# A change to a kernel

A Trainium2 kernel in Tile for eight cores. Each change is traced through the code before it is run; then its result is given, and at the end why.

## The inputs

From the reference program:

~~~python
kernel_name = 'mk_conv_preact_d2_conv_nhwc768_r2_94e408'
~~~

The reference program's inputs, by name, type and shape, before any split over the cores:

~~~text
x: bfloat16 [4, 32, 32, 384]
L0_conv_in_proj_w: bfloat16 [384, 384]
L0_conv_conv_w: bfloat16 [192, 1, 3, 3]
L0_conv_conv_b: bfloat16 [192]
L0_conv_x_proj_w: bfloat16 [4, 56, 192]
L0_conv_dt_projs_w: bfloat16 [4, 192, 24]
L0_conv_dt_projs_b: bfloat16 [4, 192]
L0_conv_A_logs: bfloat16 [768, 16]
L0_conv_Ds: bfloat16 [768]
L0_conv_out_norm_g: bfloat16 [192]
L0_conv_out_norm_b: bfloat16 [192]
L0_conv_out_proj_w: bfloat16 [384, 192]
L1_conv_w_qkv: bfloat16 [384, 1152]
L1_conv_b_qkv: bfloat16 [1152]
L1_conv_w_proj: bfloat16 [384, 384]
L1_conv_b_proj: bfloat16 [384]
L1_conv_rel_pos_h: bfloat16 [95, 32]
L1_conv_rel_pos_w: bfloat16 [95, 32]
~~~

## The kernel

This version passes the check below. Parts that the changes do not touch are left out, as marked.

~~~python
import ml_dtypes
import numpy as np
import concourse.bass as bass
import concourse.tile as tile
from concourse import mybir
from concourse.libnrt import PhysicalAddress, logical_to_physical_core_id
from concourse.replica_groups import get_dma_mask_from_physical
F32 = mybir.dt.float32
BF = mybir.dt.bfloat16
AF = mybir.ActivationFunctionType
ALU = mybir.AluOpType
AX = mybir.AxisListType
# ... lines 13 to 20 left out
def _np_consts():
# ... lines 22 to 48 left out
    c["ropeq"] = np.stack([co, si], 1).astype(bf)
    c["ropek"] = np.stack([co * sc, si * sc], 1).astype(bf)
# ... lines 51 to 59 left out
def kernel(tc, ins, outs):
    nc = tc.nc
    out = outs[0]
    V, S, G, T, Y = nc.vector, nc.scalar, nc.gpsimd, nc.tensor, nc.sync
# ... lines 64 to 66 left out
    other = (pid + 1) % 2
    from contextlib import ExitStack
    with ExitStack() as es:
        P = es.enter_context(tc.tile_pool(name="pers", bufs=1))
        W = es.enter_context(tc.tile_pool(name="work", bufs=2))
# ... lines 72 to 76 left out
        def big(name):
            return PS.tile([128, 1024], F32, name=name, tag="big", bufs=2)
        def small(name):
            return PS.tile([128, 512], F32, name=name, tag="small", bufs=3)
        def opst(name):
            return PS.tile([128, 512], F32, name=name, tag="ops", bufs=1)
        def mm(o, l, r, start=True, stop=True):
            return T.matmul(o, l, r, start=start, stop=stop)
        xtok = A.tile([128, 8, 384], BF, name="xtok")
        xv = ins["x"][0].rearrange("h w c -> (h w) c").rearrange("(i p) c -> p i c", p=128)
        for i in range(4):
            Y.dma_start(out=xtok[:, 2 * i:2 * i + 2, :], in_=xv[:, 2 * i:2 * i + 2, :])
        ident = P.tile([128, 128], BF, name="ident")
        S.dma_start(out=ident[:], in_=consts["ident"][:])
        grp = P.tile([128, 3, 32], F32, name="grp")
        S.dma_start(out=grp[:], in_=consts["grp"][:])
        grpt = P.tile([32, 384], F32, name="grpt")
        S.dma_start(out=grpt[:], in_=consts["grpt"][:])
# ... lines 95 to 105 left out
        def vec_load(q, nm):
            for s, hv in hs:
                Y.dma_start(out=vecs[:, q, s:s + 1], in_=ins[nm].rearrange("(d o) -> d o", o=1)[bass.ds(hv * 96, 96), :])
        for s, hv in hs:
            Y.dma_start(out=w1[:, s, :, :], in_=wi[bass.ds(hv, 1), :, :, :])
        for s, hv in hs:
            Y.dma_start(out=cw[:, s, :], in_=cwv[bass.ds(hv * 96, 96), :])
        dtw = A.tile([96, 4, 24], BF, name="dtw")
        Y.dma_start(out=dtw[:], in_=ins["L0_conv_dt_projs_w"].rearrange("k d r -> d k r"))
        for s, hv in hs:
            Y.dma_start(out=xpd[:, s, :, :], in_=ins["L0_conv_x_proj_w"].rearrange("k c d -> c k d")[0:24, :, bass.ds(hv * 96, 96)])
        for s, hv in hs:
            Y.dma_start(out=xpw[:, :, s, :], in_=xpv[:, :, bass.ds(hv * 96, 96)])
        vec_load(0, "L0_conv_conv_b")
        dtb = A.tile([96, 4], BF, name="dtb")
        Y.dma_start(out=dtb[:], in_=ins["L0_conv_dt_projs_b"].rearrange("k d -> d k"))
        alog = A.tile([12, 4, 128], BF, name="alog")
        av = ins["L0_conv_A_logs"].rearrange("r n -> (r n)").rearrange("(k h j p) -> h j k p", k=4, h=2, j=12)
        Y.dma_start(out=alog[:], in_=av[bass.ds(half, 1), :, :, :])
        dsk = A.tile([96, 4], BF, name="dsk")
        dsv = ins["L0_conv_Ds"].rearrange("(k d) -> d k", k=4)
        Y.dma_start(out=dsk[:], in_=dsv[bass.ds(half * 96, 96), :])
        for s, hv in hs:
            Y.dma_start(out=wo[:, :, s, :], in_=wov[:, :, bass.ds(hv * 96, 96)])
        sel = P.tile([128, 184], BF, name="sel")
# ... lines 131 to 137 stand in the diff
            m2 = W.tile([128, 3, 1], F32, name="m2")
            V.tensor_tensor(m2[:], mv[:, :, 0:1], mv[:, :, 0:1], ALU.mult)
            V.tensor_tensor(mv[:, :, 1:2], mv[:, :, 1:2], m2[:], ALU.add)
# ... lines 141 to 146 stand in the diff
            V.scalar_tensor_tensor(gs[:, 3:4], gs[:, 1:2], 1e-5, gs[:, 2:3], ALU.add, ALU.subtract)
            G.tensor_tensor(gs[:, 1:2], gs[:, 3:4], mhalf[0:32, 0:1], ALU.pow)
            V.scalar_tensor_tensor(gs[:, 2:3], gs[:, 0:1], -1.0, gs[:, 1:2], ALU.mult, ALU.mult)
# ... lines 150 to 155 stand in the diff
        xT = P.tile([128, 3, 1024], BF, name="xT")
        bs0 = W.tile([128, 3, 2, 6], F32, name="bs")
        for n in range(2):
            for c in range(3):
                pt = small("xps")
                for i in range(4):
                    mm(pt[:, i * 128:(i + 1) * 128], xtok[:, 4 * n + i, c * 128:(c + 1) * 128], ident[:])
                V.bn_stats(bs0[:, c, n, :], pt[:])
                S.copy(xT[:, c, n * 512:(n + 1) * 512], pt[:])
        H2 = (slice(0, 512), slice(512, 1024))
        xn = A.tile([128, 3, 1024], BF, name="xn")
        def warm(n, src):
            for _ in range(n):
                pt = small("warm")
                mm(pt[:], ident[:], src)
        rs0 = group_stats(bs0)
        w1T = A.tile([128, 3, 2, 2, 96], BF, name="w1T")
        for c in range(3):
            pt = small("w1t")
            for g in range(4):
                mm(pt[:, g * 96:(g + 1) * 96], w1[:, g // 2, g % 2, c * 128:(c + 1) * 128], ident[0:96, 0:96])
            S.copy(w1T[:, c, :, :, :], pt[:, 0:384].rearrange("p (a b c) -> p a b c", a=2, b=2))
        dg = A.tile([96, 2, 9, 96], BF, name="dg")
        for s in range(2):
            G.tensor_tensor(dg[:, s, :, :], ident[0:96, 0:96].unsqueeze(1).broadcast_to([96, 9, 96]),
                            cw[:, s, :].unsqueeze(2).broadcast_to([96, 9, 96]), ALU.mult)
        dtT = A.tile([24, 4, 96], BF, name="dtT")
        pt = small("dtt")
        for k in range(4):
            mm(pt[0:24, k * 96:(k + 1) * 96], dtw[:, k, :], ident[0:96, 0:96])
        S.copy(dtT[:], pt[0:24, 0:384].rearrange("p (k d) -> p k d", k=4))
        MT = A.tile([96, 2, 4, 96], BF, name="MT")
        for s in range(2):
            pt = small("mt")
            for k in range(4):
                mm(pt[0:96, k * 96:(k + 1) * 96], xpd[:, s, k, :], dtT[:, k, :])
            S.copy(MT[:, s, :, :], pt[0:96, 0:384].rearrange("p (k d) -> p k d", k=4))
        xpB = C.tile([96, 2, 4, 8, 16], BF, name="xpB")
        xpC = C.tile([96, 2, 4, 8, 16], BF, name="xpC")
        for s in range(2):
            pt = small("xpt")
            for q in range(2):
                mm(pt[0:96, q * 112:(q + 1) * 112], xpw[:, q, s, :], ident[0:112, 0:112])
            pv = pt[0:96, 0:224].rearrange("p (k c) -> p k c", k=4)
            S.copy(xpB[:, s, :, :, :], pv[:, :, 24:40].unsqueeze(2).broadcast_to([96, 4, 8, 16]))
            S.copy(xpC[:, s, :, :, :], pv[:, :, 40:56].unsqueeze(2).broadcast_to([96, 4, 8, 16]))
        Acol = C.tile([128, 48], F32, name="Acol")
        pt = small("alt")
        for k in range(4):
            mm(pt[:, 12 * k:12 * k + 12], alog[:, k, :], ident[0:12, 0:12])
        V.tensor_scalar(Acol[:], pt[:, 0:48], 80.0, None, ALU.min)
        dsum = A.tile([96, 1], F32, name="dsum")
        V.tensor_reduce(dsum[:], dsk[:], AX.X, ALU.add)
        dsd = C.tile([96, 96], BF, name="dsd")
        V.tensor_scalar(dsd[:], ident[0:96, 0:96], dsum[:, 0:1], None, ALU.mult)
        warm(8, xT[:, 2, H2[1]])
        for n in range(2):
            for i in range(3):
                V.tensor_scalar(xn[:, i, H2[n]], xT[:, i, H2[n]], rs0[:, i, 0:1], rs0[:, i, 1:2], ALU.mult, ALU.add)
        woT = P.tile([96, 2, 384], BF, name="woT")
        pad = A.tile([96, 2, 34, 34], BF, name="pad")
        G.memset(pad[:], 0.0)
        xc = C.tile([96, 2, 1024], BF, name="xc")
        xcc = C.tile([96, 2, 1024], BF, name="xcc")
        gsz = P.tile([96, 2, 1024], BF, name="gsz")
        bsz = P.tile([96, 2, 1024], BF, name="bsz")
# ... lines 222 to 224 left out
        def in_proj(s, g, n):
            pt = small(f"ip{g}")
            for c in range(3):
                mm(pt[0:96, :], w1T[:, c, s, g, :], xn[:, c, H2[n]], start=(c == 0), stop=(c == 2))
            return pt
        def bc_rep(k, which, p, eng):
            src = xc if k % 2 == 0 else xcc
            wt, store = ((xpB, Br), (xpC, Cr))[which]
            if p == 0 and k % 2 == 0:
                store[k // 2] = C.tile([128, 2, 2, 512], BF, name="BC"[which] + "r", bufs=2)
            pt = opst(f"bc{k}")
            for s in range(2):
                mm(pt[:], wt[:, s, k, :, :].rearrange("p a b -> p (a b)"), src[:, s, p::2], start=(s == 0), stop=(s == 1))
            if eng is S:
                S.copy(store[k // 2][:, k % 2, p, :], pt[:])
            else:
                V.tensor_copy(store[k // 2][:, k % 2, p, :], pt[:])
        with tc.manual_schedule(engines={mybir.EngineType.Activation}):
            for s in range(2):
                for n in range(2):
# ... lines 245 to 249 left out
                    else:
                        S.copy(dst, sv)
            for s in range(2):
                for n in range(2):
                    pt = small(f"cv{s}")
# ... lines 255 to 257 left out
                    S.activation(xc[:, s, H2[n]], pt[0:96, :], AF.Silu, bias=vecs[:, 0, s:s + 1])
                V.tensor_copy(xcc[:, s, :].rearrange("p (w h) -> p w h", w=32), xc[:, s, :].rearrange("p (h w) -> p w h", w=32))
            for k in range(4):
                src = xc if k % 2 == 0 else xcc
                pt = big(f"dt{k}")
                for p in range(2):
                    for s in range(2):
                        mm(pt[0:96, H2[p]], MT[:, s, k, :], src[:, s, p::2], start=(s == 0), stop=(s == 1))
                S.activation(delta[:, k, :], pt[0:96, :], AF.Softplus, bias=dtb[:, k:k + 1])
                (V if k < 2 else G).tensor_tensor(du[:, k, :].rearrange("p (t m) -> p t m", t=2), delta[:, k, :].rearrange("p (t m) -> p t m", t=2),
                                                   src[:, 0, :].rearrange("p (m t) -> p t m", t=2), ALU.mult)
                if k == 1:
                    for w in range(2):
                        for kk in range(2):
                            for p in range(2):
                                bc_rep(kk, w, p, V)
            S.activation(Acol[:], Acol[:], AF.Exp)
            V.tensor_scalar(Acol[:], Acol[:], -1.0, None, ALU.mult)
        for s in range(2):
            for n in range(2):
                pt = in_proj(s, 1, n)
                V.tensor_copy(gsz[:, s, H2[n]], pt[0:96, :])
        wq = P.tile([128, 3, 1152], BF, name="wq")
        bq = P.tile([128, 2, 6], BF, name="bq")
        wp = P.tile([128, 3, 384], BF, name="wp")
        ropeq = P.tile([128, 2, 512], BF, name="ropeq")
        ropek = P.tile([128, 2, 1024], BF, name="ropek")
        kext = P.tile([128, 12, 1024], BF, name="kext")
        relp = P.tile([64, 2, 4, 32], BF, name="relp")
        bvc = P.tile([128, 3], BF, name="bvc")
        bpr = P.tile([1, 384], BF, name="bpr")
        qext = P.tile([128, 12, 512], BF, name="qext")
        wqs = P.tile([128, 3, 768], BF, name="wqs")
        cen = P.tile([96, 2, 96], BF, name="cen")
        def const_loads():
            D = Y.dma_start
            bqv = ins["L1_conv_b_qkv"]
            vec_load(1, "L0_conv_out_norm_g")
            vec_load(2, "L0_conv_out_norm_b")
            yield
            D(out=cen[:], in_=consts["cen"][:])
            D(out=wp[:], in_=ins["L1_conv_w_proj"].rearrange("(i p) m -> p i m", p=128))
            yield
            for i in range(3):
                D(out=wq[:, i, :], in_=ins["L1_conv_w_qkv"][i * 128:(i + 1) * 128, :])
                yield
            D(out=bq[:, 0, :], in_=bqv[0:768].rearrange("(i p) -> p i", p=128))
            for two in range(2):
                D(out=bq[two:128:2, 1, :], in_=bqv[0:768].rearrange("(i p t) -> t p i", p=64, t=2)[1 - two])
            yield
            D(out=bvc[:], in_=bqv[768:1152].rearrange("(i p) -> p i", p=128))
            D(out=bpr[:], in_=ins["L1_conv_b_proj"].rearrange("(o c) -> o c", o=1))
            yield
            for r in range(4):
                D(out=relp[0:47, 0, r, :], in_=ins["L1_conv_rel_pos_h"][bass.ds(half * 16, 47), :])
                D(out=relp[0:63, 1, r, :], in_=ins["L1_conv_rel_pos_w"][0:63, :])
                if r % 2:
                    yield
            D(out=ropeq[:], in_=consts["ropeq"][:, :, bass.ds(half * 512, 512)])
            yield
            for a in range(2):
                D(out=ropek[:, a, :], in_=consts["ropek"][:, a, :])
                yield
            for hd in range(12):
                D(out=kext[:, hd, :], in_=consts["kstat"][hd % 4])
                yield
                if hd % 2:
                    D(out=qext[:, hd - 1, :], in_=consts["zero"][:])
                    D(out=qext[:, hd, :], in_=consts["zero"][:])
                    yield
        one1 = P.tile([1, 128], BF, name="one1")
        G.memset(one1[:], 1.0)
        onec = P.tile([96, 1], BF, name="onec")
        G.memset(onec[:], 1.0)
        bpv = P.tile([1, 384], BF, name="bpv")
        rt = P.tile([128, 128], BF, name="rt")
        def side_work():
            for s in range(2):
                pt = opst("wot")
                for i in range(3):
# ... lines 338 to 369 stand in the diff
        hb = [C.tile([128, 2, 514], BF, name=f"hb{i}") for i in range(3)]
        for t_ in hb:
            G.memset(t_[:, :, 0:1], 0.0)
            G.memset(t_[:, :, 513:514], 0.0)
        one16 = C.tile([16, 96], BF, name="one16")
        G.memset(one16[:], 1.0)
        yps = big("yps")
        for p in range(2):
            mm(yps[0:96, H2[p]], dsd[:], xc[:, 0, p::2], start=True, stop=False)
        nil = C.tile([16, 512], BF, name="nil")
        G.memset(nil[:], 0.0)
        def y_acc(k, p, lhs, rhs, stop=False):
            if k % 2 == 0:
                mm(yps[0:96, H2[p]], lhs, rhs, start=False, stop=stop)
                return
            rv = rhs.rearrange("p (a b h) -> p b h a", a=16, b=2)
            yv = yps[0:96, :].rearrange("p (b h q a) -> p b q h a", b=2, h=16, q=2)
            for b in range(2):
                mm(yv[:, b, p, :, :], lhs, rv[:, b, :, :], start=False, stop=stop)
# ... lines 389 to 395 stand in the diff
        def where(b):
            dr, j = b // 12, b % 12
            F, L = (0, 1) if dr == 0 else (1, 0)
            return dr, j, F, L
        def load(b):
            dr, j, F, L = where(b)
            dtr = WA.tile([128, 2, 1024], BF, name="dtr", bufs=2)
            dur = WA.tile([128, 2, 1024], BF, name="dur", bufs=2)
            r = slice(8 * j, 8 * j + 8)
            for t_, src in ((dtr, delta), (dur, du)):
                Y.dma_start(out=t_[:], in_=src[r, 2 * dr:2 * dr + 2, :].unsqueeze(1).broadcast_to([8, 16, 2, 1024]))
            st[b] = dict(dtr=dtr, dur=dur)
        def decay(b):
            dr, j, F, L = where(b)
            d = st[b]
            ds = big("dsum")
            for t in range(2):
                for p in range(2):
                    mm(ds[:, H2[t]], spread[:, 128 * j:128 * j + 128], delta[:, 2 * dr + t, H2[p]], start=(p == 0), stop=(p == 1))
            a = WA.tile([128, 2, 2, 512], BF, name="a", bufs=3)
            ap = WA.tile([128, 2, 512], F32, name="ap", bufs=3)
            for t in range(2):
                c = 12 * (2 * dr + t) + j
                S.activation(a[:, t, :, :].rearrange("p a b -> p (a b)"), d["dtr"][:, t, :], AF.Exp, scale=Acol[:, c:c + 1])
            for t in range(2):
                c = 12 * (2 * dr + t) + j
                S.activation(ap[:, t, :], ds[:, H2[t]], AF.Exp, scale=Acol[:, c:c + 1])
            d.update(a=a, ap=ap)
        def inject(b):
# ... lines 425 to 428 left out
            for t in range(2):
                (V if b == 0 else G).tensor_tensor(db[:, t, :, :], dv[:, t, :, :], Br[dr][:, t, :, :], ALU.mult)
            d.update(db=db)
        def fold(b):
# ... lines 433 to 435 left out
            V.tensor_tensor(t1[:], d["a"][:, :, L, :], d["db"][:, :, F, :], ALU.mult)
            bps = []
            for t in range(2):
                bp = small("bp")
                mm(bp[:], ident[:], t1[:, t, :], start=True, stop=False)
                mm(bp[:], ident[:], d["db"][:, t, L, :], start=False, stop=True)
                bps.append(bp)
            d["bp"] = bps
        def cross(b):
# ... lines 445 to 447 left out
            V.tensor_tensor(cfa[:], d["a"][:, :, F, :], Cr[dr][:, :, F, :], ALU.mult)
            d["cfa"] = cfa
        def scan(b):
# ... lines 451 to 453 left out
            for t in range(2):
                o, x0, x1_ = h[:, t, 1:513], d["ap"][:, t, :], d["bp"][t][:]
                if dr == 0:
                    V.tensor_tensor_scan(o, x0, x1_, 0.0, ALU.mult, ALU.add)
                else:
                    V.tensor_tensor_scan(o[:, ::-1], x0[:, ::-1], x1_[:, ::-1], 0.0, ALU.mult, ALU.add)
        def emit_y(b):
# ... lines 461 to 463 left out
            pv_ = slice(0, 512) if dr == 0 else slice(2, 514)
            g1 = WA.tile([128, 2, 512], BF, name="g1", bufs=2)
            g2 = WA.tile([128, 2, 512], BF, name="g2", bufs=2)
            V.tensor_tensor(g1[:], h[:, :, 1:513], Cr[dr][:, :, L, :], ALU.mult)
            V.tensor_tensor(g2[:], d["cfa"][:], h[:, :, pv_], ALU.mult)
# ... lines 469 to 474 left out
        def direct_a(k):
            F = k // 2
            cb = WA.tile([16, 512], BF, name="cb", bufs=1)
            V.tensor_tensor(cb[:], Br[k // 2][0:16, k % 2, F, :], Cr[k // 2][0:16, k % 2, F, :], ALU.mult)
            dct[k] = opst("cb_ps")
            mm(dct[k][0:96, :], one16[:], cb[:])
        def direct_b(k):
            F = k // 2
            tm = WA.tile([96, 512], BF, name="tm", bufs=1)
            V.tensor_tensor(tm[:], dct[k][0:96, :], du[:, k, H2[F]], ALU.mult)
            y_acc(k, F, ident[0:96, 0:96], tm[:])
        with tc.manual_schedule(engines={E.Activation, E.DVE, E.PE, E.SP, E.Pool}):
# ... lines 487 to 495 left out
            for b in range(NB):
                if b >= 1:
                    for _ in range(2):
                        next(loads, None)
                if b + 3 < NB:
                    load(b + 3)
                if b + 2 < NB:
                    inject(b + 2)
                if b == 1:
                    for s in range(2):
                        G.tensor_scalar(gcol[:, s:s + 1], vecs[:, 1, s:s + 1], 1.0 / 192, None, ALU.mult)
                        G.tensor_copy(gcol[:, 2 + s:3 + s], vecs[:, 2, s:s + 1])
                scan(b)
                if b + 1 < NB:
                    fold(b + 1)
                    cross(b + 1)
# ... lines 512 to 528 stand in the diff
                pass
            for _ in loads:
                pass
        esW.close()
        esC.close()
        B = es.enter_context(tc.tile_pool(name="pb", bufs=1, reuse_waits="tile"))
# ... lines 535 to 544 stand in the diff
                d = logical_to_physical_core_id(l ^ 1, arm.node_id_4, trn_type="TRN2")
                pa = PhysicalAddress.from_phys(d)
                mask = get_dma_mask_from_physical(arm.pa.phys, d)
                cc.remote_dma(yo[:], yy[:], remote_sem=cc.sems[0], pid=pa.pnc, routing_id=pa.rid, dma_engine_mask=mask)
                cc.wait_inc(cc.sems[0], bin(mask).count("1"), acquire=[yo[:]])
        man = tc.manual_schedule(engines={E.Activation, E.DVE, E.PE, E.Pool})
        man.__enter__()
        bdh = B.tile([128, 16, 4, 32], BF, name="bdh")
        bdw = B.tile([128, 32, 4, 32], BF, name="bdw")
        V.memset(bdh[:], 0.0)
        V.memset(bdw[:], 0.0)
        for hh in range(4):
            r = slice(32 * hh, 32 * hh + 32)
            for dst, n, o, blk in ((bdh, 16, 31, (hh + 1) % 4), (bdw, 32, 64 + 31, (hh + 2) % 4)):
                b = rt[r, o:o + 1]
                V.tensor_copy(dst[r, :, blk, :], bass.AP(b.tensor, b.offset, [b.ap[0], [1, n], [-1, 32]]))
        x1 = B.tile([128, 3, 1024], BF, name="x1")
        x1q = B.tile([128, 3, 512], BF, name="x1q")
        bs1 = W.tile([128, 3, 2, 6], F32, name="bs")
# ... lines 564 to 590 stand in the diff
            for s in range(2):
                V.tensor_tensor(yc[:, s, H2[n]], ycp[n][0:96, H2[s]], gsz[:, s, H2[n]], ALU.mult)
            if n == 0:
                x1_base(0, 0)
            for i in range(4):
                for s in range(2):
                    c0 = n * 512 + i * 128
                    mm(vp[:, 4 * n + i:4 * n + i + 1], sq[:, s, c0:c0 + 128], onec[:], start=(s == 0), stop=(s == 1))
            rstd = W.tile([128, 4], F32, name="rstd")
            V.tensor_scalar(rstd[:], vp[:, 4 * n:4 * n + 4], 1.0 / 192, 1e-5, ALU.mult, ALU.add)
            rb = W.tile([128, 4], BF, name="rstb")
            G.tensor_tensor(rb[:], rstd[:], mhalf[:, 0:4], ALU.pow)
            rstb.append(rb)
            if n == 0:
                x1_base(0, 1)
        x1_base(0, 2)
        rp = big("rp")
# ... lines 608 to 622 stand in the diff
            V.tensor_scalar(x2q[:, i, :], x1[:, i, bass.ds(half * 512, 512)], rs1[:, i, 0:1], rs1[:, i, 1:2], ALU.mult, ALU.add)
        for i in range(3):
            V.tensor_scalar(x2[:, i, H2[0]], x1[:, i, H2[0]], rs1[:, i, 0:1], rs1[:, i, 1:2], ALU.mult, ALU.add)
# ... lines 626 to 703 stand in the diff
            mx = WB.tile([128, 1], BF, name="mx", bufs=6)
            V.tensor_reduce(mx[:], pt[:], AX.X, ALU.max, negate=True)
# ... lines 706 to 752 stand in the diff
                    r = l % 8
                    phys = [logical_to_physical_core_id(l - r + i, arm.node_id_4, trn_type="TRN2") for i in range(8)]
                    if r:
                        pa = PhysicalAddress.from_phys(phys[0])
                        mask = get_dma_mask_from_physical(arm.pa.phys, phys[0])
                        cc.remote_dma(every[c][:, r, :, :], fin[c][:], remote_sem=cc.sems[0], pid=pa.pnc, routing_id=pa.rid, dma_engine_mask=mask)
                    else:
# ... lines 760 to 794 stand in the diff
~~~

## The check

Each version is built for the chip and then run in the instruction-level simulator with its race detector on. The run must end, and the outputs must be finite and agree with the reference within bounds. A version can fail by a data race, a semaphore race, a deadlock, NaN or inf, wrong values, a read of memory that it has not written, or a refusal by the build. The simulator fills memory that was never written with NaN and refuses most reads of bytes that still belong to an earlier tile. Tile gives a tile its slot at its first write; tiles of one tag take their slots in the order in which the code first writes them, while other ready work may be reordered; a deadlock over slots is found when the kernel is built.

## Change 1, to the kernel above

~~~diff
--- before.py
+++ after.py
@@ -131,7 +131,7 @@
         S.dma_start(out=sel[:], in_=consts["sel"][:])
         mhalf = P.tile([128, 8], F32, name="mhalf")
         G.memset(mhalf[:], -0.5)
-        def group_stats(bs):
+        def group_stats(bs, fill=None):
             mv = W.tile([128, 3, 2], F32, name="mv")
             for i in range(3):
                 V.bn_aggr(mv[:, i, :], bs[:, i, :, :])
@@ -141,6 +141,8 @@
             gp = opst("gp")
             for i in range(3):
                 mm(gp[0:32, 0:2], grp[:, i, :], mv[:, i, :], start=(i == 0), stop=(i == 2))
+            if fill is not None:
+                warm(3, fill)
             gs = W.tile([32, 4], F32, name="gs")
             V.tensor_copy(gs[:, 0:2], gp[0:32, 0:2])
             V.tensor_tensor(gs[:, 2:3], gs[:, 0:1], gs[:, 0:1], ALU.mult)
@@ -150,6 +152,8 @@
             gb = opst("gb")
             for i in range(3):
                 mm(gb[:, 2 * i:2 * i + 2], grpt[:, i * 128:(i + 1) * 128], gs[:, 1:3])
+            if fill is not None:
+                warm(2, fill)
             rs = W.tile([128, 3, 2], F32, name="rs")
             V.tensor_copy(rs[:], gb[:, 0:6].rearrange("p (a b) -> p a b", a=3))
             return rs
@@ -338,32 +342,31 @@
                     mm(pt[0:96, i * 128:(i + 1) * 128], wo[:, i, s, :], ident[:])
                 S.copy(woT[:, s, :], pt[0:96, 0:384])
                 yield
-            for s in range(2):
-                S.activation(gsz[:, s, :], gsz[:, s, :], AF.Silu)
-            yield
-            for s in range(2):
-                S.activation(bsz[:, s, :], gsz[:, s, :], AF.Identity, scale=gcol[:, 2 + s:3 + s])
-                yield
-                S.activation(gsz[:, s, :], gsz[:, s, :], AF.Identity, scale=gcol[:, s:s + 1])
-                yield
+            pt = opst("relt")
+            mm(pt[:, 0:47], relp[0:47, 0, :, :].rearrange("p a b -> p (a b)"), ident[0:47, 0:47])
+            mm(pt[:, 64:127], relp[0:63, 1, :, :].rearrange("p a b -> p (a b)"), ident[0:63, 0:63])
+            S.copy(rt[:, 0:47], pt[:, 0:47])
+            S.copy(rt[:, 64:127], pt[:, 64:127])
+            yield
+            pt = opst("bpv_ps")
+            for i in range(3):
+                mm(pt[0:1, 0:384], bvc[:, i:i + 1], wp[:, i, :], start=(i == 0), stop=False)
+            mm(pt[0:1, 0:384], one1[:, 0:1], bpr[:], start=False, stop=True)
+            S.copy(bpv[:], pt[0:1, 0:384])
+            yield
+        def wqs_work():
             for i in range(3):
                 wv = wq[:, i, 0:768].rearrange("p (m t) -> p m t", t=2)
                 ws = wqs[:, i, :].rearrange("p (m t) -> p m t", t=2)
                 S.copy(ws[:, :, 0:1], wv[:, :, 1:2])
                 S.copy(ws[:, :, 1:2], wv[:, :, 0:1])
                 yield
-            pt = opst("relt")
-            mm(pt[:, 0:47], relp[0:47, 0, :, :].rearrange("p a b -> p (a b)"), ident[0:47, 0:47])
-            mm(pt[:, 64:127], relp[0:63, 1, :, :].rearrange("p a b -> p (a b)"), ident[0:63, 0:63])
-            S.copy(rt[:, 0:47], pt[:, 0:47])
-            S.copy(rt[:, 64:127], pt[:, 64:127])
-            yield
-            pt = opst("bpv_ps")
-            for i in range(3):
-                mm(pt[0:1, 0:384], bvc[:, i:i + 1], wp[:, i, :], start=(i == 0), stop=False)
-            mm(pt[0:1, 0:384], one1[:, 0:1], bpr[:], start=False, stop=True)
-            S.copy(bpv[:], pt[0:1, 0:384])
-            yield
+        def gate_work():
+            for s in range(2):
+                S.activation(gsz[:, s, :], gsz[:, s, :], AF.Silu)
+            for s in range(2):
+                S.activation(bsz[:, s, :], gsz[:, s, :], AF.Identity, scale=gcol[:, 2 + s:3 + s])
+                S.activation(gsz[:, s, :], gsz[:, s, :], AF.Identity, scale=gcol[:, s:s + 1])
         gcol = C.tile([96, 4], F32, name="gcol")
         spread = C.tile([96, 1536], BF, name="spread")
         Y.dma_start(out=spread[:], in_=consts["spread"][:])
@@ -389,7 +392,7 @@
         esA.close()
         esW = ExitStack()
         WA = esW.enter_context(tc.tile_pool(name="wa", bufs=2, reuse_waits="tile"))
-        side, loads = side_work(), const_loads()
+        side, wside, loads = side_work(), wqs_work(), const_loads()
         E = mybir.EngineType
         NB = 24
         st = {}
@@ -512,17 +515,17 @@
                 if b + 2 < NB:
                     decay(b + 2)
                 emit_y(b)
-                m, dk = b % 12, 2 * (b // 12)
-                if m in (2, 4):
-                    direct_a(dk + m // 4)
-                elif m in (3, 5):
-                    direct_b(dk + m // 5)
-                elif b in (1, 6, 7, 8):
-                    i = max(0, b - 5)
-                    for p in range(2):
-                        bc_rep(2 + i // 2, i % 2, p, S)
-                if b >= 2 and m not in (2, 3, 4, 5):
+                if b < 8:
+                    bc_rep(2 + b // 2 % 2, b // 4, b % 2, S)
+                elif b < 12 or 14 <= b < 18:
+                    i = b - 8 if b < 12 else b - 10
+                    (direct_b if i % 2 else direct_a)(i // 2)
+                else:
                     next(side, None)
+                if b in (14, 15, 16):
+                    next(wside)
+                if b == NB - 2:
+                    gate_work()
             for p in range(2):
                 mm(yps[0:96, H2[p]], one16[:], nil[:], start=False, stop=True)
             for _ in side:
@@ -535,10 +538,10 @@
         WB = es.enter_context(tc.tile_pool(name="wb", bufs=2, reuse_waits="tile"))
         vext = B.tile([128, 8, 12, 33], BF, name="vext")
         G.memset(vext[:, :, :, 32:33], 1.0)
-        yy = B.tile([96, 1024], BF, name="yy")
-        yo = B.tile([96, 1024], BF, name="yo")
-        S.copy(yy[:, 0::2], yps[0:96, 0:512])
-        V.tensor_copy(yy[:, 1::2], yps[0:96, 512:1024])
+        yy = B.tile([96, 2, 512], BF, name="yy")
+        yo = B.tile([96, 2, 512], BF, name="yo")
+        S.copy(yy[:, 0, :], yps[0:96, 0:512])
+        V.tensor_copy(yy[:, 1, :], yps[0:96, 512:1024])
         with tc.collective(replica_groups=GROUPS, shared_outs=[yo[:]], sems=1) as cc:
             for arm in tc.SwitchCoreId([mybir.EngineType.Pool], n=128):
                 l = arm.logical
@@ -564,27 +567,29 @@
         yg = B.tile([96, 2, 1024], BF, name="yg")
         yc = B.tile([96, 2, 1024], BF, name="yc")
         sq = B.tile([96, 2, 1024], BF, name="sq")
+        def tok(t_, n):
+            return t_[:, :, n * 256:(n + 1) * 256].rearrange("c p m -> c m p")
         ycp = [big(f"yc{n}") for n in range(2)]
         for n in range(2):
             for s in range(2):
-                mm(ycp[n][0:96, H2[s]], cen[:, s, :], yy[:, H2[n]], start=True, stop=False)
+                mm(ycp[n][0:96, H2[s]], cen[:, s, :], tok(yy, n), start=True, stop=False)
         warm(6, xT[:, 2, H2[1]])
         for n in range(2):
             for s in range(2):
-                mm(ycp[n][0:96, H2[s]], cen[:, 1 - s, :], yo[:, H2[n]], start=False, stop=True)
+                mm(ycp[n][0:96, H2[s]], cen[:, 1 - s, :], tok(yo, n), start=False, stop=True)
         vp = opst("vp")
         rp = None
         rstb = []
         xps_ = {}
         def x1_base(n, i):
-            xps_[n, i] = small("x1p")
-            mm(xps_[n, i][:], ident[:], xT[:, i, H2[n]], start=True, stop=False)
-            for s in range(2):
-                mm(xps_[n, i][:], woT[:, s, i * 128:(i + 1) * 128], bsz[:, s, H2[n]], start=False, stop=False)
+            xps_[n, i] = (x1b[:, H2[i]] if i < 2 else opst("x1o")[:]) if n else small("x1p")[:]
+            mm(xps_[n, i], ident[:], xT[:, i, H2[n]], start=True, stop=False)
+            for s in range(2):
+                mm(xps_[n, i], woT[:, s, i * 128:(i + 1) * 128], bsz[:, s, H2[n]], start=False, stop=False)
         def x1_gate(n, i):
             for s in range(2):
-                mm(xps_[n, i][:], woT[:, s, i * 128:(i + 1) * 128], yg[:, s, H2[n]], start=False, stop=(s == 1))
-            S.copy(x1[:, i, H2[n]], xps_[n, i][:])
+                mm(xps_[n, i], woT[:, s, i * 128:(i + 1) * 128], yg[:, s, H2[n]], start=False, stop=(s == 1))
+            S.copy(x1[:, i, H2[n]], xps_[n, i])
         for n in range(2):
             for s in range(2):
                 S.activation(sq[:, s, H2[n]], ycp[n][0:96, H2[s]], AF.Square, scale=1.0 / 192)
@@ -608,15 +613,18 @@
         for n in range(2):
             for i in range(4):
                 mm(rp[0:96, n * 512 + i * 128:n * 512 + (i + 1) * 128], rstb[n][:, i:i + 1].broadcast_to([128, 96]), ident[:])
+            if n == 0:
+                x1b = big("x1b")
+                for i in range(3):
+                    x1_base(1, i)
             for s in range(2):
                 V.tensor_tensor(yg[:, s, H2[n]], yc[:, s, H2[n]], rp[0:96, H2[n]], ALU.mult)
         for n in range(2):
             for i in range(3):
-                if n:
-                    x1_base(n, i)
                 x1_gate(n, i)
-                V.bn_stats(bs1[:, i, n, :], xps_[n, i][:])
-        rs1 = group_stats(bs1)
+                V.bn_stats(bs1[:, i, n, :], xps_[n, i])
+        warm(4, xT[:, 2, H2[1]])
+        rs1 = group_stats(bs1, xT[:, 2, H2[1]])
         x2 = B.tile([128, 3, 1024], BF, name="x2")
         x2q = B.tile([128, 3, 512], BF, name="x2q")
         for i in range(3):
@@ -626,78 +634,97 @@
             S.activation(x2[:, i, H2[1]], x1[:, i, H2[1]], AF.Identity, scale=rs1[:, i, 0:1], bias=rs1[:, i, 1:2])
         G.tensor_copy(x1q[:], x1[:, :, bass.ds(half * 512, 512)])
         def qkv_group(g):
-            prod = []
-            for a, wt in ((0, wq), (1, wqs)):
-                pt = small("qps")
+            def proj(a, w, x):
+                pt = small("qk")
                 for i in range(3):
-                    mm(pt[:], wt[:, i, g * 128:(g + 1) * 128], x2q[:, i, :], start=(i == 0), stop=(i == 2))
-                m_ = WB.tile([128, 512], BF, name=f"qm{a}")
-                V.scalar_tensor_tensor(m_[:], pt[:], bq[:, a, g:g + 1], ropeq[:, a, :], ALU.add, ALU.mult)
-                prod.append(m_)
-                yield
+                    mm(pt[:], w[:, i, :], x[:, i, :], start=(i == 0), stop=(i == 2))
+                return pt
+            wa = (wq, wqs)
+            qm = []
+            for a in range(2):
+                pt = proj(a, wa[a][:, :, g * 128:(g + 1) * 128], x2q)
+                qm.append(WB.tile([128, 512], BF, name=f"qm{a}"))
+                V.scalar_tensor_tensor(qm[a][:], pt[:], bq[:, a, g:g + 1], ropeq[:, a, :], ALU.add, ALU.mult)
+                if a == 0:
+                    yield
             qst = WB.tile([128, 3, 512], BF, name="qst")
-            qr = qst[:, 0, :]
-            V.tensor_tensor(qr, prod[0][:], prod[1][:], ALU.add)
-            if g == 0:
-                for hh in range(4):
-                    r = slice(32 * hh, 32 * hh + 32)
-                    G.tensor_copy(qext[r, hh, :], qst[r, 0, :])
-            prod = []
-            for a, wt in ((0, wq), (1, wqs)):
-                m_ = WB.tile([128, 1024], BF, name=f"km{a}")
-                for n in range(2):
-                    pt = small("kps")
-                    for i in range(3):
-                        mm(pt[:], wt[:, i, 384 + g * 128:384 + (g + 1) * 128], x2[:, i, H2[n]], start=(i == 0), stop=(i == 2))
-                    V.scalar_tensor_tensor(m_[:, H2[n]], pt[:], bq[:, a, 3 + g:4 + g], ropek[:, a, H2[n]], ALU.add, ALU.mult)
-                    yield
-                prod.append(m_)
+            V.tensor_tensor(qst[:, 0, :], qm[0][:], qm[1][:], ALU.add)
             for hh in range(4):
                 r = slice(32 * hh, 32 * hh + 32)
-                eng = V if g == 0 or (g == 1 and hh < 2) else G
-                eng.tensor_tensor(kext[r, 4 * g + hh, :], prod[0][r, :], prod[1][r, :], ALU.add)
+                if g == 0:
+                    G.tensor_copy(qext[r, hh, :], qst[r, 0, :])
+                else:
+                    G.dma_start(out=qext[r, 4 * g + hh, :], in_=qst[r, 0, :])
+            yield
+            km = [WB.tile([128, 1024], BF, name=f"km{a}") for a in range(2)]
+            def kpart(a, n):
+                pt = proj(a, wa[a][:, :, 384 + g * 128:384 + (g + 1) * 128], x2[:, :, H2[n]])
+                V.scalar_tensor_tensor(km[a][:, H2[n]], pt[:], bq[:, a, 3 + g:4 + g], ropek[:, a, H2[n]], ALU.add, ALU.mult)
+            def rel_send(part, hs_):
+                for hh in hs_:
+                    r = slice(32 * hh, 32 * hh + 32)
+                    Y.dma_start(out=qext[r, 4 * g + (hh - part) % 4, :], in_=qst[r, part, :])
+            kpart(0, 0)
+            yield
+            kpart(1, 0)
             rh = small("rh")
             for h in range(16):
                 mm(rh[:, h * 32:(h + 1) * 32], bdh[:, h, :, :].rearrange("p a b -> p (a b)"), qst[:, 0, h * 32:(h + 1) * 32])
-            if g == 0:
-                for hh in range(4):
-                    r = slice(32 * ((hh + 1) % 4), 32 * ((hh + 1) % 4) + 32)
-                    S.copy(qext[r, hh, :], rh[r, :])
-            else:
+            if g:
                 S.copy(qst[:, 1, :], rh[:])
             yield
+            kpart(0, 1)
+            if g:
+                rel_send(1, (0, 1))
             rw = small("rw")
             qv = qst[:, 0, :].rearrange("p (h w) -> p w h", w=32)
             for w in range(32):
                 mm(rw[:, w * 16:(w + 1) * 16], bdw[:, w, :, :].rearrange("p a b -> p (a b)"), qv[:, w, :])
             rv = rw[:].rearrange("p (w h) -> p w h", h=16)
-            if g == 0:
+            if g:
+                S.copy(qst[:, 2, :].rearrange("p (h w) -> p w h", w=32), rv)
+            else:
                 for hh in range(4):
+                    r = slice(32 * ((hh + 1) % 4), 32 * ((hh + 1) % 4) + 32)
+                    S.copy(qext[r, hh, :], rh[r, :])
                     r = slice(32 * ((hh + 2) % 4), 32 * ((hh + 2) % 4) + 32)
                     S.copy(qext[r, hh, :].rearrange("p (h w) -> p w h", w=32), rv[r])
-            else:
-                S.copy(qst[:, 2, :].rearrange("p (h w) -> p w h", w=32), rv)
-                for hh in range(4):
-                    r = slice(32 * hh, 32 * hh + 32)
-                    for part in range(3):
-                        (Y if part else G).dma_start(out=qext[r, 4 * g + (hh - part) % 4, :], in_=qst[r, part, :])
-            yield
+            yield
+            kpart(1, 1)
+            for hh in range(4):
+                r = slice(32 * hh, 32 * hh + 32)
+                eng = V if hh == 0 or (g == 0 and hh == 1) else G
+                eng.tensor_tensor(kext[r, 4 * g + hh, :], km[0][r, :], km[1][r, :], ALU.add)
+            if g == 0:
+                return
+            rel_send(1, (2, 3))
+            yield
+            rel_send(2, (0, 1))
+            yield
+            rel_send(2, (2, 3))
+            yield
+        def v_work():
+            for tk in range(8):
+                pt = small("vps")
+                for i in range(3):
+                    mm(pt[:, 0:384], x2[:, i, tk * 128:(tk + 1) * 128], wq[:, i, 768:1152], start=(i == 0), stop=(i == 2))
+                S.copy(vext[:, tk, :, 0:32], pt[:, 0:384].rearrange("p (h d) -> p h d", h=12))
+                yield
         for _ in qkv_group(0):
             pass
-        for tk in range(8):
-            pt = small("vps")
-            for i in range(3):
-                mm(pt[:, 0:384], x2[:, i, tk * 128:(tk + 1) * 128], wq[:, i, 768:1152], start=(i == 0), stop=(i == 2))
-            S.copy(vext[:, tk, :, 0:32], pt[:, 0:384].rearrange("p (h d) -> p h d", h=12))
-        CH = [(0, 1), (2, 3)]
-        steps = [(c, hd) for c in range(len(CH)) for hd in range(12)]
-        every = [B.tile([128, 8, 2, 384], BF, name=f"every{c}") for c in range(len(CH))]
-        osu = [B.tile([128, 2, 12, 33], F32, name=f"osu{c}") for c in range(len(CH))]
-        fin = [B.tile([128, 2, 384], BF, name=f"fin{c}") for c in range(len(CH))]
-        mxs, prs = {}, {}
+        CH = [(0, 2), (2, 1), (3, 1)]
+        steps = []
+        for g, c in ((0, 0), (0, 2), (1, 0), (2, 0), (1, 2)):
+            steps += [[(4 * g + h, c), (4 * g + h, c + 1)] for h in range(4)]
+        steps += [[(hd, q), (hd + 1, q)] for q in (2, 3) for hd in (8, 10)]
+        NS = len(steps)
+        every = [B.tile([128, 8, n, 384], BF, name=f"every{c}") for c, (_, n) in enumerate(CH)]
+        fin = [B.tile([128, n, 384], BF, name=f"fin{c}") for c, (_, n) in enumerate(CH)]
+        osu = B.tile([128, 4, 12, 33], F32, name="osu")
+        oTs = B.tile([128, 3, 4, 128], BF, name="oTs")
+        prs = {}
         def row_max(s, i):
-            c, hd = steps[s]
-            qt = CH[c][i]
+            hd, qt = steps[s][i]
             pt = big("sqk")
             for u in range(2):
                 mm(pt[:, u * 512:(u + 1) * 512], qext[:, hd, qt * 128:(qt + 1) * 128], kext[:, hd, u * 512:(u + 1) * 512])
@@ -706,47 +733,55 @@
             mr = 32 * ((hd + 3) % 4)
             Y.dma_start(out=qext[mr:mr + 1, hd, qt * 128:(qt + 1) * 128], in_=mx[:])
         def expo(s, j):
-            c, hd = steps[s]
-            q0 = CH[c][0] * 128
+            (h0, q0), (h1, q1) = steps[s]
             if j == 0:
                 prs[s] = WB.tile([128, 8, 256], BF, name="pr", bufs=3)
             pt = small("sps")
             for u in range(2):
-                kt = 2 * j + u
-                mm(pt[:, u * 256:(u + 1) * 256], kext[:, hd, kt * 128:(kt + 1) * 128], qext[:, hd, q0:q0 + 256])
+                kt = slice((2 * j + u) * 128, (2 * j + u + 1) * 128)
+                if h0 == h1:
+                    mm(pt[:, u * 256:(u + 1) * 256], kext[:, h0, kt], qext[:, h0, q0 * 128:q0 * 128 + 256])
+                else:
+                    for v, (hd, qt) in enumerate(steps[s]):
+                        mm(pt[:, u * 256 + v * 128:u * 256 + v * 128 + 128], kext[:, hd, kt], qext[:, hd, qt * 128:qt * 128 + 128])
             S.activation(prs[s][:, 2 * j:2 * j + 2, :], pt[:].rearrange("p (a b) -> p a b", a=2), AF.Exp)
         ops_t = {}
         def pv(s, i):
-            c, hd = steps[s]
+            (h0, q0), (h1, q1) = steps[s]
             if i == 0:
                 ops_t[s] = opst("ops")
+            hd = steps[s][i][0]
             for kt in range(8):
                 mm(ops_t[s][:, i * 33:(i + 1) * 33], prs[s][:, kt, i * 128:(i + 1) * 128], vext[:, kt, hd, :], start=(kt == 0), stop=(kt == 7))
             if i == 1:
-                S.copy(osu[c][:, :, hd, :], ops_t[s][:, 0:66].rearrange("p (a b) -> p a b", a=2))
+                S.copy(osu[:, q0:q1 + 1, h0:h1 + 1, :].rearrange("p q h d -> p (q h) d") if h0 != h1 else osu[:, q0:q1 + 1, h0, :],
+                       ops_t[s][:, 0:66].rearrange("p (a b) -> p a b", a=2))
         ov = out.rearrange("b h w c -> (b h w) c").rearrange("(r a p) c -> p r a c", r=8, p=128)
-        def finish(c):
-            rc = WB.tile([128, 24, 1], F32, name="rc")
-            ou = osu[c][:].rearrange("p a h d -> p (a h) d")
-            V.reciprocal(rc[:], ou[:, :, 32:33])
-            osb = WB.tile([128, 2, 384], BF, name="osb")
-            for a in range(2):
-                V.tensor_tensor(osb[:, a, :].rearrange("p (h d) -> p h d", h=12), osu[c][:, a, :, 0:32], rc[:, 12 * a:12 * a + 12, :].broadcast_to([128, 12, 32]), ALU.mult)
-            yield
-            for a, qt in enumerate(CH[c]):
-                pt = small("oT")
-                for i in range(3):
-                    mm(pt[:, i * 128:(i + 1) * 128], osb[:, a, i * 128:(i + 1) * 128], ident[:])
-                oT = WB.tile([128, 384], BF, name="oTs")
-                V.tensor_copy(oT[:], pt[:, 0:384])
-                fp = small("fp")
-                mm(fp[:, 0:384], one1[:], bpv[:], start=True, stop=False)
-                for i in range(3):
-                    mm(fp[:, i * 128:(i + 1) * 128], x1q[:, i, qt * 128:(qt + 1) * 128], ident[:], start=False, stop=False)
-                for i in range(3):
-                    mm(fp[:, 0:384], oT[:, i * 128:(i + 1) * 128], wp[:, i, :], start=False, stop=(i == 2))
-                S.copy(fin[c][:, a, :], fp[:, 0:384])
-                yield
+        def norm(q0, n, g):
+            hs_ = slice(4 * g, 4 * g + 4)
+            rc = WB.tile([128, n, 4, 1], F32, name="rc")
+            V.reciprocal(rc[:], osu[:, q0:q0 + n, hs_, 32:33])
+            osb = WB.tile([128, n, 128], BF, name="osb")
+            V.tensor_tensor(osb[:].rearrange("p a (h d) -> p a h d", h=4), osu[:, q0:q0 + n, hs_, 0:32], rc[:].broadcast_to([128, n, 4, 32]), ALU.mult)
+            yield
+            pt = small("oT")
+            for a in range(n):
+                mm(pt[:, a * 128:(a + 1) * 128], osb[:, a, :], ident[:])
+            V.tensor_copy(oTs[:, g, q0:q0 + n, :].rearrange("p a b -> p (a b)"), pt[:, 0:n * 128])
+            yield
+        fps = {}
+        def proj_base(qt):
+            fps[qt] = small("fp")
+            mm(fps[qt][:, 0:384], one1[:], bpv[:], start=True, stop=False)
+            for i in range(3):
+                mm(fps[qt][:, i * 128:(i + 1) * 128], x1q[:, i, qt * 128:(qt + 1) * 128], ident[:], start=False, stop=False)
+            for g in range(2):
+                mm(fps[qt][:, 0:384], oTs[:, g, qt, :], wp[:, g, :], start=False, stop=False)
+        def proj_end(c, a):
+            qt = CH[c][0] + a
+            mm(fps[qt][:, 0:384], oTs[:, 2, qt, :], wp[:, 2, :], start=False, stop=True)
+            S.copy(fin[c][:, a, :], fps[qt][:, 0:384])
+        def send(c):
             with tc.collective(replica_groups=GROUPS, shared_outs=[every[c][:]], sems=1, stream=f"gather{c}") as cc:
                 for arm in tc.SwitchCoreId([mybir.EngineType.Pool], n=128):
                     l = arm.logical
@@ -760,35 +795,55 @@
                         cc.wait_entry_barrier(synchronizes=[every[c][:]])
                         n = sum(bin(get_dma_mask_from_physical(phys[i], phys[0])).count("1") for i in range(1, 8))
                         cc.wait_inc(cc.sems[0], n, acquire=[every[c][:]])
-            a0, a1 = CH[c][0], CH[c][-1] + 1
-            qs = (G, G) if c == 0 else (Y, S)
-            qs[0].dma_start(out=ov[:, 0, a0:a1, :], in_=fin[c][:])
-            for r in range(1, 8):
-                qs[r % 2].dma_start(out=ov[:, r, a0:a1, :], in_=every[c][:, r, :, :])
-            yield
-        NS = len(steps)
-        side = [qkv_group(1)]
-        for s in range(-2, NS + 1):
+        def write(c):
+            a0, n = CH[c]
+            last = c == len(CH) - 1
+            Y.dma_start(out=ov[:, 0, a0:a0 + n, :], in_=fin[c][:])
+            for a in range(n):
+                for i, (r0, r1) in enumerate(((1, 5), (5, 8))):
+                    (S if last and i else Y).dma_start(out=ov[:, r0:r1, a0 + a, :], in_=every[c][:, r0:r1, a, :])
+        def finish(c):
+            q0, n = CH[c]
+            yield from norm(q0, n, 2)
+            for a in range(n):
+                proj_base(q0 + a)
+                proj_end(c, a)
+                yield
+            send(c)
+            yield
+            write(c)
+        def chain(*gens):
+            for g_ in gens:
+                yield from g_
+        sched = {0: lambda: qkv_group(1), 4: lambda: qkv_group(2), 8: lambda: chain(norm(0, 2, 0), norm(2, 2, 0)),
+                 13: lambda: norm(0, 2, 1), 16: lambda: finish(0), 20: lambda: norm(2, 2, 1), 22: lambda: finish(1)}
+        side = v_work()
+        for s in range(-2, NS):
+            if s in sched:
+                for _ in side:
+                    pass
+                side = sched[s]()
+            if s in (8, 9, 10):
+                G.memset(every[s - 8][:, 1:8, :, :], 0.0)
             for i in range(2):
                 if s + 2 < NS:
                     row_max(s + 2, i)
-                if 0 <= s < NS:
+                if 0 <= s:
                     expo(s, 2 * i)
                     expo(s, 2 * i + 1)
                 if s >= 1:
                     pv(s - 1, i)
-                for it in side:
-                    next(it, None)
-                    if s < 0:
-                        next(it, None)
-            if s in (1, 5):
-                for _ in side[0]:
-                    pass
-                side = [qkv_group(2)] if s == 1 else []
-            if s in (2, 11):
-                G.memset(every[s // 10][:, 1:8, :, :], 0.0)
-            if s == 12:
-                side = [finish(0)]
+                next(side, None)
+                if s < 0:
+                    next(side, None)
+        proj_base(3)
+        for i in range(2):
+            pv(NS - 1, i)
+        for _ in side:
+            pass
+        for _ in norm(3, 1, 2):
+            pass
+        proj_end(2, 0)
         man.__exit__(None, None, None)
-        for _ in finish(1):
-            pass
+        send(2)
+        write(2)
~~~

### Trace

1. Hunks in order.
 - `group_stats` takes `fill` and adds `warm(3)`/`warm(2)` on PE: PSUM tag "small".
 - `side_work` is split into `side_work`, `wqs_work`, `gate_work`: buffers gsz, bsz, wqs, rt, bpv; PSUM tag "ops".
 - The scan loop gets a new schedule for `bc_rep`, `direct_a`/`direct_b`, side work and gates.
 - `yy`/`yo` become `[96, 2, 512]`, read through `tok`.
 - `x1_base(1, i)` moves to a "big" tile `x1b` and an "ops" tile `x1o`.
 - `qkv_group` is reordered; the V projection becomes `v_work`.
 - Attention steps are pairs over four q tiles; `osu` is one tile `[128, 4, 12, 33]`; new `norm`, `proj_base`, `proj_end`, `send`, `write`, and the table `sched`.

2. `fill`: does a closure over `warm` exist in time? `rs0 = group_stats(bs0)` passes no fill; only `group_stats(bs1, ...)` does, after `def warm`. Between `gp` and `gb` (one "ops" slot) stands `V.tensor_copy(gs[:, 0:2], gp[0:32, 0:2])`, which frees gp. The warm tiles take "small" slots with no reader but PE's own order. Closed.

3. Scan loop, `bc_rep(2 + b // 2 % 2, b // 4, b % 2, S)`: b=0 gives (2,0,0), b=1 (2,0,1), b=2 (3,0,0), b=3 (3,0,1), b=4 (2,1,0), b=7 (3,1,1). The tile is made at k=2, p=0, at b=0 for Br and b=4 for Cr. The first use of `Br[1]` is `inject(12)` at b=10, and of `Cr[1]` is `cross(12)` at b=11. Both are complete by then.

4. `direct_*`: b=8 gives a(0), 9 b(0), 10 a(1), 11 b(1), 14 a(2), 15 b(2), 16 a(3), 17 b(3). Side runs at b=12, 13, 18 to 23: woT, woT, relt, bpv. Does another printed "ops" tile fall between an a and its b? No: `next(wside)` at 14, 15, 16 uses no PSUM.

5. Loads: `const_loads` has 30 yields, two per trip from b=1, so relp (yields 8 and 9) is issued by b=5, wq by b=3. `next(wside)` at 14 and relt at 18 follow. `gate_work` at b=22 reads gcol written at b=1. The order Silu, bsz, gsz is kept per s.

6. `tok`: yps columns 0:512 are even tokens, so token 2m+p sits at `[p, m]`. `t_[:, :, n*256:(n+1)*256]` as "c m p" gives tokens n*512 onwards in order. The moving operand is `[96, 256, 2]` against a flat 512-column output; the counts agree. The Trainium skill states no rule against a strided moving operand. Exact shape checking by the builder is not shown.

7. x1 tiles: "big" has 2 slots: ycp0, ycp1, then rp takes the first and x1b the second, after the `yc` and `sq` reads. `x1o` follows vp, last read by `rstd` for n=1. Each matmul group has its own bank: x1b halves are 2 KiB each, x1o is one bank. `gp` follows `bn_stats` of (1,2). Closed.

8. `qkv_group`: for g=0 the "small" order is rh, kpart(0,1), rw, then the S copies of rh and rw, then kpart(1,1). Three slots suffice, and kpart(1,1) needs only a slot that an earlier read has freed. For g>0 `rel_send(1, ...)` puts source block hh into head (hh-1)%4, the block (head+1)%4 that g=0 also uses. Group 1 is drained at s=4, before `row_max(8)` at s=6; group 2 at s=8, before `row_max(12)` at s=10. `v_work` has 8 yields and gets 2 trips × 4 nexts. Closed.

9. `steps` indices: (0,0) is 0-3, (0,2) is 4-7, (1,0) is 8-11, (2,0) is 12-15, (1,2) is 16-19, then 20 = heads 8,9 at q=2, 21 = heads 10,11 at q=2, 22 and 23 the same at q=3. NS=24.

10. Who writes `osu`, and when? `pv(s - 1, i)` does the `S.copy(osu[...])` only `if i == 1`. So step k reaches osu in trip k+1, at i=1. In each trip i=0 runs `pv(s - 1, 0)` and then `next(side, None)`. Question: does `norm` start at i=0 of a trip whose i=1 still owes it a head?
 - s=8, norm(0,2,0): steps 0-3 written by trip 4. Fine. norm(2,2,0) begins on the third next, trip 9; step 7 is written in trip 8. Fine.
 - s=13, norm(0,2,1): step 11 is written in trip 12. Fine.
 - s=16, `finish(0)` → `norm(0, 2, 2)`: heads 8-11, q 0-1, steps 12-15. Step 15 (head 11) is copied by `pv(15, 1)` in trip 16 at i=1. The first next comes at i=0 and runs to norm's first yield.

11. At s=16, i=0 the emitted order is `pv(15, 0)` matmuls, then `V.reciprocal(rc[:], osu[:, q0:q0 + n, hs_, 32:33])` and the V multiply over `osu[:, 0:2, 8:12, 0:32]`, and only afterwards the copy of head 11. Could an earlier statement have filled `osu[:, 0:2, 11, :]`? The only writer of osu is the copy in `pv`, there is no memset, and head 11 at q 0-1 appears only in step 15. Could draining delay norm? `for _ in side: pass` drains norm(0,2,1), not the new generator. Could Tile reorder the read behind the write? Dependencies follow traced order, so the later S.copy becomes a write after a read. The read is therefore of bytes never written as osu.

12. The same slip recurs: s=20, norm(2,2,1) needs step 19, copied in trip 20 at i=1; s=22, norm(2,1,2) needs step 21, copied in trip 22 at i=1. Three places of one kind.

13. What would the read see? `B` is opened after `esW.close()` and `esC.close()`, so its tiles may lie over earlier tiles' bytes. The read meets either an earlier tile's bytes, which the simulator refuses, or never-written NaN. Both are a read of memory this version has not written.

14. Tail: finish(1) gets four nexts at s=22 and 23 (norm, oT, projection, send), so only `write(1)` remains. `proj_base(3)` holds one "small" slot while norm(3,1,2) takes one more: no slot cycle. `every` is memset at s=8, 9, 10, before the first `send`. Sums: `every` and `osu` keep their total bytes, oTs adds 3 KiB; growth is small.

15. Ranking: the first certain fault on every schedule is `norm(0, 2, 2)` at s=16 reading head 11 before `pv(15, 1)` stores it. A refusal over the operand form in step 6, or over the `"p q h d -> p (q h) d"` merge, is only possible. NaN as the label is the alternative for the same read. The forecast is a read of unwritten memory.

Verdict before the run: it reads memory that it has not written, or goes out of bounds (chance of passing: 4 in 100).

### Result

The version read memory that it had not written, or went out of bounds.

~~~text
concourse.bass_interp.WorkerFailure: Worker process crashed during simulation: 1 (exit code 1), 2 (exit code 1), 3 (exit code 1), 4 (exit code 1), 5 (exit code 1), 6 (exit code 1), 7 (exit code 1), 8 (exit code 1)
Worker 1 raised RuntimeError: Attempt to read data for sbuf tensor osu_2200 (id: 329) accessed memory that's potentially conflicting with
- a_1535 (line 418, id: 280)
(The other workers' errors are in this exception's `raised`, and on stderr.)
~~~

## Trying a fix

Steps 10 to 13 found it: osu_2200 (id 329) is read before its late head is copied, over bytes of a_1535 (line 418, id 280). A repair must hold side back until pv(s - 1, 1) at s=16, 20 and 22; one guard on next(side, None) mends all three.

~~~diff
--- before.py
+++ after.py
@@ -834,5 +834,6 @@
                 if s >= 1:
                     pv(s - 1, i)
-                next(side, None)
+                if i or s not in (16, 20, 22):
+                    next(side, None)
                 if s < 0:
                     next(side, None)
~~~

The first norm statements now follow the copy of steps 15, 19 and 21. finish(0) keeps 7 nexts against 5 yields, norm(2, 2, 1) keeps 3 against 2, and finish(1) keeps 3, so its send moves to the tail drain, still inside the manual schedule. proj_base(3) then holds one of three small slots. The remaining risk is a fault in the sends or output writes that the crash hid; it looks modest. Chance of passing: 82 in 100.

The patched version passed the check.

The run confirms that the read no longer meets `a`'s bytes and that nothing behind it fails in the simulator; the patched version was not run on a chip. The guard cures the fault at s=16. It also stands at s=20 and 22, which no run tested alone. It gives up one `next` in each of those three trips, and with it the in-loop place of `send(1)`. No printed line shows another place to mend.

## Why change 1 failed

Rule: where a generator reads what the loop stores, the `next` that runs it to that read must come after the last of the stores it reads, in traced order, because Tile orders a read only behind writes traced before it. An earlier `next` that does not reach the read is harmless: the chain set at `s=8` starts in trip 8 before step 7 is stored, and reads step 7 only at its third `next`, in trip 9. Here that order comes from the two halves of a trip: `pv(s - 1, i)` stores only `if i == 1`, while `next(side, None)` runs in both.

Before the change, `side = [finish(0)]` was set after both halves of its trip, and `finish(1)` ran after the loop.

By the code a chip would be harmed too: head 11 would be normalised from leftover bytes.

The trace in hindsight. The forecast before the first run was right, and steps 10 and 11 decided it.

Step 14 holds in "`every` and `osu` keep their total bytes": for `every`, 2 × 8·2·384·2 = 24,576 bytes per partition before, and 12,288 + 6,144 + 6,144 after; for `osu`, 2 × 3,168 against 6,336. So does "oTs adds 3 KiB" for the pool `B` (3·4·128·2 = 3,072). Its four nexts for `finish(1)` belong to the failing version; in the patched version there are three, so `send(1)` and `write(1)` both remain for the drain.

Step 13 left open a refusal or NaN; the message settles it as a refusal. The doubts in steps 6 and 15 about operand forms close: the build went through, and the patched version keeps those lines and passes. Step 12's two further places are guarded there as well.

To carry over. When a generator-driven consumer is scheduled against a software-pipelined loop, find the trip and the half-trip in which the last producer's store is emitted, and check that the `next` that runs the generator's read comes after it, not merely in the same trip.
